# A change to a kernel

A Trainium2 kernel in Tile. Each change is traced through the code before it is run; then its result is given, and at the end why.

## The inputs

From the reference program:

~~~python
kernel_name = 'mk_adj_resnorm_d2_adj_512_b29884'
def setup_inputs(seed: int = 0):
    np.random.seed(seed)
    _w = jnp.asarray
    def _rec_inputs():
        import jax
        import jax.numpy as jnp
        _gk = jax.random.key(seed)
        x = -0.0005207 + 1.001 * jax.random.normal(jax.random.fold_in(_gk, 1), (4096, 512), jnp.float32)
        _a = jax.random.bernoulli(jax.random.fold_in(_gk, 2), 0.0078125, (4096, 4096))
        _af = _a.astype(jnp.float32)
        adj = _af
        return x, adj
    x, adj = _rec_inputs()
    def _L0_gnn_setup():
        import jax, jax.numpy as jnp
        import numpy as np
        N = 4096
        IN = 512
        D = 128
        H = 4
        SLOPE = 0.2
        NEG = -1e+30
        key = jax.random.key(seed)
        ks = jax.random.split(key, 8)
        stdv = 1.0 / np.sqrt(H * D)
        inputs = jax.random.normal(ks[0], (N, IN), jnp.float32)
        adjacency = jax.random.randint(ks[1], (N, N), 0, 2).astype(jnp.float32)
        weight = jax.random.uniform(ks[2], (IN, H * D), jnp.float32, -stdv, stdv)
        weight_u = jax.random.uniform(ks[3], (H, D, 1), jnp.float32, -1.0, 1.0)
        weight_v = jax.random.uniform(ks[4], (H, D, 1), jnp.float32, -1.0, 1.0)
        bias = jax.random.uniform(ks[5], (1, H * D), jnp.float32, -stdv, stdv)
        proj_w = jax.random.normal(ks[6], (IN, H * D), jnp.float32) * 0.02
        proj_b = jnp.zeros((H * D,), jnp.float32)
        return {'inputs': inputs, 'adjacency': adjacency, 'weight': weight, 'weight_u': weight_u, 'weight_v': weight_v, 'bias': bias, 'proj_w': proj_w, 'proj_b': proj_b}
    _L0_gnn_all = _L0_gnn_setup()
    _L0_gnn_in = {k: v for k, v in _L0_gnn_all.items() if k in ('weight', 'weight_u', 'weight_v', 'bias', 'proj_w', 'proj_b', )}
    del _L0_gnn_all
    def _L1_gnn_setup():
        import jax, jax.numpy as jnp
        import numpy as np
        N = 4096
        INPUT_DIM = 512
        KEY_DIM = 64
        OUT_DIM = 512
        N_HEADS = 8
        IDENTITY_BIAS = 0.01
        MASK_VAL = 1e+16
        def _xavier(key, shape, gain=np.sqrt(2.0)):
            std = gain * np.sqrt(2.0 / (shape[-2] + shape[-1]))
            return jax.random.normal(key, shape, dtype=jnp.float32) * np.float32(std)
        key = jax.random.key(seed)
        kx, ka, kk, kq, kv, ko = jax.random.split(key, 6)
        node_matrix = jax.random.normal(kx, (N, INPUT_DIM), dtype=jnp.float32)
        adjacency_matrix = jax.random.bernoulli(ka, 0.01, (N, N)).astype(jnp.float32)
        Wks = _xavier(kk, (N_HEADS, INPUT_DIM, KEY_DIM))
        Wqs = _xavier(kq, (N_HEADS, INPUT_DIM, KEY_DIM))
        Wvs = _xavier(kv, (N_HEADS, INPUT_DIM, KEY_DIM))
        Wo = _xavier(ko, (N_HEADS, KEY_DIM, OUT_DIM))
        return {'node_matrix': node_matrix, 'adjacency_matrix': adjacency_matrix, 'Wks': Wks, 'Wqs': Wqs, 'Wvs': Wvs, 'Wo': Wo}
    _L1_gnn_all = _L1_gnn_setup()
    _L1_gnn_in = {k: v for k, v in _L1_gnn_all.items() if k in ('Wks', 'Wqs', 'Wvs', 'Wo', )}
    del _L1_gnn_all
    return {
        "x": x,
        "adj": adj,
        "L0_gnn_weight": _L0_gnn_in["weight"],
        "L0_gnn_weight_u": _L0_gnn_in["weight_u"],
        "L0_gnn_weight_v": _L0_gnn_in["weight_v"],
        "L0_gnn_bias": _L0_gnn_in["bias"],
        "L0_gnn_proj_w": _L0_gnn_in["proj_w"],
        "L0_gnn_proj_b": _L0_gnn_in["proj_b"],
        "L1_gnn_Wks": _L1_gnn_in["Wks"],
        "L1_gnn_Wqs": _L1_gnn_in["Wqs"],
        "L1_gnn_Wvs": _L1_gnn_in["Wvs"],
        "L1_gnn_Wo": _L1_gnn_in["Wo"],
    }
~~~

## The kernel

This version passes the check below. Parts that the changes do not touch are left out, as marked.

~~~python
from contextlib import ExitStack
import concourse.bass as bass
import concourse.tile as tile
from concourse import mybir
from concourse.masks import make_identity
from concourse._compat import with_exitstack
F32 = mybir.dt.float32
BF16 = mybir.dt.bfloat16
I32 = mybir.dt.int32
F8 = mybir.dt.float8e4
AF = mybir.ActivationFunctionType
ALU = mybir.AluOpType
AX = mybir.AxisListType
DRAM = bass.MemoryType.DRAM
PSUM = bass.MemoryType.PSUM
P = 128
# ... lines 17 to 29 left out
    def at(self, steps, fn):
        self.todo.append((self.n + steps, fn))
    def step(self):
        self.n += 1
        due = [fn for n, fn in self.todo if n <= self.n]
        self.todo = [(n, fn) for n, fn in self.todo if n > self.n]
        for fn in due:
            fn()
# ... lines 38 to 57 left out
):
    nc = tc.nc
    N, D = x.shape
    H0, D0, _ = weight_u.shape
    H1, _, KD = wks.shape
    NT = N // P
    NG = NT // 4
    KC = D // P
    PW = 1024
    NP = N // PW
# ... lines 68 to 71 left out
    small = ctx.enter_context(tc.tile_pool(name="gsmall", bufs=3))
# ... lines 73 to 147 left out
                        "sums": small.tile([P, heads, NP], F32, name="sums"),
# ... lines 149 to 167 left out
    with tc.tile_pool(name="l0", bufs=1) as l0:
# ... lines 169 to 171 left out
        with tc.tile_pool(name="l0s", bufs=2) as sp, \
                tc.tile_pool(name="l0sp", bufs=2, space=PSUM) as ps:
# ... lines 174 to 198 left out
                    s_ps = ps.tile([P, D], F32, name="s_ps")
# ... lines 200 to 212 left out
                    base = sp.tile([P, D], F32, name="base")
# ... lines 214 to 223 left out
        with tc.tile_pool(name="l0w", bufs=2) as wp, \
                tc.tile_pool(name="l0r", bufs=LA + 2) as ring, \
                tc.tile_pool(name="l0p", bufs=1, space=PSUM) as ps:
# ... lines 227 to 261 left out
    with tc.tile_pool(name="l1", bufs=1) as l1:
# ... lines 263 to 266 left out
        with tc.tile_pool(name="l1s", bufs=2) as sp, \
                tc.tile_pool(name="l1sp", bufs=2, space=PSUM) as ps:
# ... lines 269 to 290 left out
                        nc.tensor.matmul(k_ps, w3["wk"][:, c, m * P:(m + 1) * P], xT[:, c, :],
                                         start=(c == 0), stop=(c == KC - 1))
# ... lines 293 to 295 left out
                        nc.tensor.matmul(q_ps, w3["wq"][:, c, m * P:(m + 1) * P], xT[:, c, :],
                                         start=(c == 0), stop=(c == KC - 1))
# ... lines 298 to 302 left out
                        nc.tensor.matmul(v_ps, xT[:, c, t * P:(t + 1) * P], w3["wv"][:, c, :],
                                         start=(c == 0), stop=(c == KC - 1))
                    nc.scalar.activation(v[:, 4 * g + t, :], v_ps, AF.Copy)
        with tc.tile_pool(name="l1w", bufs=2) as wp, \
                tc.tile_pool(name="l1r", bufs=LA + 2) as ring, \
                tc.tile_pool(name="l1p", bufs=1, space=PSUM) as ps:
# ... lines 309 to 337 left out
                s_ps = ps.tile([P, PW], F32, name="s_ps", bufs=2)
# ... lines 339 to 386 left out
):
    nc = tc.nc
    N, D = x.shape
    H0, D0, _ = weight_u.shape
    H1, _, KD = wks.shape
    NT = N // P
    G = 512
    NG = N // G
    GT = G // P
    KC = D // P
# ... lines 397 to 401 left out
    W = 1024
    NW = N // W
    WT = W // P
    CJ = 4
    NCJ = NT // CJ
# ... lines 407 to 409 left out
    SQ = 32
    NQ = P // SQ
    HG = G // 2
# ... lines 413 to 416 left out
    small = main.enter_context(tc.tile_pool(name="small", bufs=6))
# ... lines 418 to 471 left out
    def wait_by_tile(name, bufs, **kw):
        return tc.tile_pool(name=name, bufs=bufs, reuse_waits="tile", **kw)
# ... lines 474 to 476 left out
    xp = right.enter_context(tc.tile_pool(name="xp", bufs=2, space=PSUM, side="right"))
    later = Later()
    order = (1, 5, 2, 6, 7, 3, 4)
    of_weights = {5: ((1, 0), (1, 1), ALU.add), 6: (5, (0, 0), ALU.subtract),
                  7: ((0, 0), (1, 0), ALU.subtract), 3: ((0, 1), 6, ALU.subtract)}
    of_features = {5: ((0, 1), (0, 0), ALU.subtract), 6: ((1, 1), 5, ALU.subtract),
                   7: ((1, 1), (0, 1), ALU.subtract), 4: ((1, 0), 6, ALU.subtract)}
    plain_weights = {1: (0, 0), 2: (0, 1), 4: (1, 1), 7: (1, 0)}
    plain_features = {1: (0, 0), 2: (1, 0), 3: (1, 1)}
    with tc.tile_pool(name="l0", bufs=NG) as l0, \
            tc.tile_pool(name="l0t", bufs=NCJ) as adjT_p, \
            tc.tile_pool(name="l0w", bufs=2) as wp, \
            tc.tile_pool(name="op", bufs=6, space=PSUM) as op:
# ... lines 490 to 518 left out
        def load_fr(w, h):
            fr_t[w, h] = wp.tile([P, 2, W], F32, name="fr_t")
            src = fr_d[w]
# ... lines 522 to 547 left out
        with tc.tile_pool(name="l0s", bufs=2) as sp:
# ... lines 549 to 576 left out
            def factors(g, s4):
# ... lines 578 to 583 left out
                src = fs[g][:, 1].rearrange("p t h -> p h t")
                nc.scalar.activation(fr[:, 0], src, AF.Copy)
                nc.scalar.activation(fr[:, 1], src, AF.Exp, scale=1.0 - SLOPE)
                flat = fs[g].rearrange("p k t h -> p k (t h)")
# ... lines 588 to 592 left out
                for h in range(H0):
                    dst = s4[:, h] if h else s0
# ... lines 595 to 598 left out
                def rest():
# ... lines 600 to 603 left out
                    dst = fr_d[g * G // W][:, :, r0:r0 + G].rearrange(
# ... lines 605 to 611 left out
            beside = {}
# ... lines 613 to 622 left out
            early = {5: lambda: signs(0, 0, 0), 8: lambda: front(0, 0, 0), 9: lambda: front(0, 0, 1),
# ... lines 624 to 639 left out
            def combine_w(engine, kind, which):
# ... lines 641 to 644 left out
                for i in which:
                    dst, a, b = of[i]
# ... lines 647 to 654 left out
            x_s, sb = {}, {}
            def room(tag):
                if tag == "y_sb":
                    return sp.tile([P, G // SQ, P], F32, name="y_sb", bufs=3).rearrange(
# ... lines 659 to 693 left out
            tiles, base = {}, {}
# ... lines 695 to 703 left out
            def product(g, s4, kind, i):
                if i in (1, 5, 6, 7):
                    tiles[kind, i] = op.tile([P, G], F32, name="o_ps")
                out = tiles[kind, {2: 1, 3: 5, 4: 7}.get(i, i)]
                more = i in (2, 3, 4)
                xb, wb = x_of(g, i), w_of(kind, i)
                for t in range(2):
                    for c in range(2):
                        nc.tensor.matmul(out[:, t * HD:(t + 1) * HD], xb[:, c, t * P:(t + 1) * P],
                                         wb[:, c, :], start=not more and t == 0 and c == 0,
                                         stop=c == 1, skip_group_check=True)
                if i == 1:
                    if kind == "b":
                        for n in range(2):
                            base[n] = sp.tile([P, 2, D], F32, name="base", bufs=3)
                    elif g == NG - 1:
                        places = room("y_sb").rearrange("p s c r -> p s (c r)")
                        sb.update({("s", 1): places[:, 0], ("s", 5): places[:, 1],
                                   ("b", 1): places[:, 2], ("b", 5): places[:, 3]})
                    else:
                        sb.update({("s", 1): room("z"), ("s", 5): room("z"),
                                   ("b", 1): room("az"), ("b", 5): room("az")})
                u2, p5 = sb[kind, 1], sb[kind, 5]
                last = block_of(kind, s4, 1, 1)
                if i in (1, 5):
                    nc.scalar.activation(sb[kind, i], out, AF.Copy)
                elif i == 2:
                    nc.scalar.activation(block_of(kind, s4, 0, 0), as_block(out, kind), AF.Copy)
                elif i == 6:
                    nc.vector.tensor_tensor(u2, out, u2, op=ALU.add)
                elif i == 7:
                    nc.vector.tensor_tensor(last, as_block(out, kind), as_block(u2, kind),
                                            op=ALU.add)
                    nc.gpsimd.tensor_tensor(last, last, as_block(p5, kind), op=ALU.add)
                else:
                    n, m = (0, 1) if i == 3 else (1, 0)
                    nc.vector.tensor_tensor(block_of(kind, s4, n, m), as_block(out, kind),
                                            as_block(u2, kind), op=ALU.add)
                if kind == "b" and i in (3, 4):
                    n = (3, 4).index(i)
                    engine = nc.vector if g == NG - 1 else nc.gpsimd
                    engine.tensor_tensor(base[n], base[n],
                                            bb[:, None, :].to_broadcast([P, 2, D]), op=ALU.add)
                    later.at(1, lambda t=base[n]: nc.sync.dma_start(
                        base_d[g][:, 2 * n:2 * n + 2, :], t))
# ... lines 749 to 769 left out
            uv_ps = [xp.tile([P, H0, D0], F32, name="x_ps") for _ in range(2)]
            usual = [(kind, i) for i in (1, 5, 2, 6, 7, 3, 4) for kind in ("s", "b")]
            begin = [(kind, i) for kind in ("s", "b") for i in (1, 2, 5, 6, 7, 3, 4)]
            end = [(kind, i) for kind in ("s", "b") for i in (1, 5, 2, 6, 7, 3, 4)]
            for g in range(NG):
                fs[g] = l0.tile([P, 2, GT, H0], F32, name="f")
                s4 = sp.tile([P, H0, GT, W0], F32, name="s4")
                plan = end if g == NG - 1 else usual if g else begin
                todo = {}
                for k, (i, wait, n, m) in enumerate(
                        ((2, 1, 0, 0), (3, 0, 0, 1), (7, 3, 1, 1), (4, 0, 1, 0))):
                    todo.setdefault(plan.index(("s", i)) + wait if g else 7 + k, []).append((n, m))
                for k, (kind, i) in enumerate(plan):
# ... lines 783 to 799 left out
                    first = 0 if g else 10
# ... lines 801 to 813 left out
        turn_p = right.enter_context(wait_by_tile("turn", 2, side="right"))
        wk = turn_p.tile([P, KC, H1, KD], F32, name="wk", bufs=1)
# ... lines 816 to 834 left out
        def block(w, m, c):
            return w.rearrange("p c h k -> p c (h k)")[:, 2 * c:2 * c + 2,
                                                       m * D // 2:(m + 1) * D // 2]
        with wait_by_tile("l0v", 2) as vp:
            pools[1] = vp, vp
            def beside_unit(w, h, j):
# ... lines 841 to 855 left out
                if w + 1 < NW:
                    for c in range(NCJ):
                        first, step = (48, 8) if w else (50, 8)
# ... lines 859 to 871 left out
                elif NT <= u < NT + KC * NQ:
                    load_w(wk, wks, (u - NT) // NQ, (u - NT) % NQ)
                elif u == NT + KC * NQ + CJ:
                    nc.vector.tensor_tensor(wk_low, block(wk, 1, 0), block(wk, 1, 1), op=ALU.add)
                elif u >= 2 * NT and u % CJ == 0:
# ... lines 877 to 883 left out
            def finish(w, h, o):
# ... lines 885 to 887 left out
                def invert(k):
                    width = min(BK, WT - k * BK)
                    den = small.tile([P, BK], F32, name="den")
                    nc.vector.tensor_scalar(den[:, 0:width], o[k][:, 0:width, D0], 1e-30, None,
                                            op0=ALU.max)
                    rinv[k] = small.tile([P, BK], F32, name="rinv")
                    nc.vector.reciprocal(rinv[k][:, 0:width], den[:, 0:width])
                def divide(t):
                    k, b = t // BK, t % BK
                    nc.scalar.activation(agg_t[w][:, t, h, :], o[k][:, b, 0:D0], AF.Copy,
                                         scale=rinv[k][:, b:b + 1])
                for k in range(len(o)):
                    later.at(2, lambda k=k: invert(k))
                for t in range(WT):
                    later.at(4 + t, lambda t=t: divide(t))
                    if h == H0 - 1:
                        later.at(5 + t, lambda t=t: add_base(w, t))
                        later.at(10 + 5 * t // 2 if w + 1 < NW else 12 + 2 * t,
                                 lambda t=t: close(w, t))
            def add_base(w, t):
                i = w * WT + t
                nc.gpsimd.dma_start(agg_t[w][:, t].rearrange("p h d -> p (h d)"),
                                    base_d[i // GT][:, i % GT, :], accum_op=ALU.add)
            def close(w, t):
# ... lines 912 to 914 left out
                def normalise():
                    nc.scalar.activation(y, y, AF.Identity, bias=nb, scale=rs)
                    nc.sync.dma_start(x1_d[i // GT][i % GT * P:(i % GT + 1) * P, :], y)
                later.at(5 if w + 1 < NW else 6, normalise)
            for n, (w, h, j) in enumerate(steps):
# ... lines 920 to 922 left out
                if j == 0:
                    o_t[w, h] = [op.tile([P, G], F32, name="o_ps")[:, 0:BK * W0].rearrange(
                        "p (b d) -> p b d", b=BK) for _ in range((WT + BK - 1) // BK)]
                o = o_t[w, h]
                p = p_t.pop((w, h, j))
                s = sup[w * H0 + h, j // GT][:, j % GT, :]
                for t in range(WT):
                    nc.tensor.matmul(o[t // BK][:, t % BK, :], p[:, t * P:(t + 1) * P], s,
                                     start=(j == 0 and t % BK == 0), stop=(j == NT - 1),
                                     skip_group_check=True)
                if j == NT - 1:
                    finish(w, h, o_t.pop((w, h)))
                later.step()
            for _ in range(2 + WT):
                later.step()
    with wait_by_tile("l1", 1) as l1, wait_by_tile("l1a", 2) as lp, \
            wait_by_tile("l1p", 3, space=PSUM) as ps:
        wo_sb = l1.tile([P, KC, D], F32, name="wo_sb")
        nc.scalar.dma_start(wo_sb, wo.rearrange("(c a) k e -> (a k) c e", a=HP))
        kt, vt, qt, at, mdt, pt, pw, q_sum, o_t, o_sb, on_t = ({} for _ in range(11))
        def load_adjT(w, c):
            at[w, c] = lp.tile([P, CJ, W], F8, name="adjT1", bufs=NCJ + 3)
            nc.sync.dma_start(at[w, c], adjT_d[w][c])
        def mask(g, j):
            r = g * G % W
            return at[g * G // W, j // CJ][:, j % CJ, r:r + G]
        def finish_md(g, t):
            if t == 0:
                mdt[g] = lp.tile([P, GT, G], F32, name="md", bufs=1)
            nc.scalar.activation(mdt[g][:, t, :], mask(g, g * GT + t), AF.Copy)
            d = mdt[g][:, t, t * P:(t + 1) * P]
            nc.gpsimd.affine_select(out=d, in_=d, compare_op=ALU.not_equal, base=0,
                                    fill=1.0100501670841679, pattern=[[-1, P]],
                                    channel_multiplier=1)
        def load_kv(g, m, c):
            kt[g, m, c] = lp.tile([P, 2 * G], F32, name="k_sb", bufs=3)
            nc.sync.dma_start(kt[g, m, c], k_d[m][c].rearrange("p a r -> p (a r)"))
            vt[g, m, c] = lp.tile([P, CH, P], F32, name="v_sb", bufs=3)
            nc.sync.dma_start(vt[g, m, c], v_d[m][c])
        def load_q(g, m):
            qt[g, m] = lp.tile([P, G], F32, name="q_sb")
            nc.sync.dma_start(qt[g, m], q_d[m][g])
        def score(g, m, j):
            s = ps.tile([P, HP, G], F32, name="s_ps")
            a = j % CH * P
            k = kt[g, m, j // CH]
            for c in range(0, P, MS):
                for e in range(HP):
                    r = slice(e * KD, (e + 1) * KD)
                    nc.tensor.matmul(s[c:c + MS, e, :], k[r, a + c:a + c + MS],
                                     qt[g, m][r, :], start=True, stop=True)
            return s
        first = {}
        with wait_by_tile("l1s", 2) as sp:
            wq = sp.tile([P, KC, H1, KD], F32, name="wq", bufs=1)
            wv = sp.tile([P, KC, H1, KD], F32, name="wv", bufs=1)
            def load_all(dst, src):
                for c in range(KC):
                    for a in range(NQ):
                        load_w(dst, src, c, a)
            load_all(wq, wqs)
            def spare():
                return lp.tile([P, 2, 2, D // 2], F32, name="adjT1", bufs=NCJ + 3)
            wk_s, wq_s = [spare()], [spare() for _ in range(2)]
            wk_s = {5: wk_low, 6: wk_s[0][:, 0], 3: wk_s[0][:, 1], 7: block(wk, 1, 0)}
# ... lines 988 to 997 stand in the diff
                engine.tensor_tensor(sums[i], a, c, op=op)
# ... lines 999 to 1019 stand in the diff
                            for r in range(2):
                                for c in range(2):
                                    nc.tensor.matmul(
                                        half[:, r, :],
                                        x[:, c, (2 * n + r) * P:(2 * n + r + 1) * P], a[:, c, :],
                                        start=not more and r == 0 and c == 0, stop=c == 1,
                                        skip_group_check=True)
                        else:
                            for c in range(2):
# ... lines 1029 to 1034 stand in the diff
                        nc.scalar.activation(dst[:, k * n:(k + 1) * n], src, AF.Copy)
                def store(c, queue=nc.sync):
                    for n in range(2):
                        m, g = 2 * (int(c[0]) - 1) + n, 2 * pair + int(c[1]) - 1
                        if kind == "v":
                            queue.dma_start(
                                v_d[m][g // 2][:, g % 2 * GT:(g % 2 + 1) * GT, :],
                                out[c].rearrange("p (t d) -> p t d", t=GT)[
                                    :, :, n * P:(n + 1) * P])
                        else:
                            queue.dma_start(k_d[m][g // 2][:, g % 2, :] if kind == "k"
# ... lines 1046 to 1069 stand in the diff
                    elif i == 5:
                        copy(p5, t[i])
                    elif i == 2:
# ... lines 1073 to 1096 stand in the diff
                def bring(n):
                    load_x1(*halves[n], turn_p if pair % 2 else sp)
                def turn(n):
# ... lines 1100 to 1149 stand in the diff
        right.close()
        with wait_by_tile("l1w", 2) as wp, wait_by_tile("l1o", 1, space=PSUM) as op:
            NB = 3
            later = Later()
            pairs = [(g, m) for g in range(NG) for m in range(NP1)]
            units = [(g, m, j) for g, m in pairs for j in range(NT)]
            index = {u: n for n, u in enumerate(units)}
            diagonal = {index[g - 1, NP1 - 1, 0] + (g + 1) * GT + t: (g, t)
                        for g in range(1, NG) for t in range(GT)}
            def loads(u):
                n = index[u]
                g, m, j = u
                if j % CH == 0:
                    if n + CH < len(units):
                        g1, m1, j1 = units[n + CH]
                        if j1 == 0:
                            load_q(g1, m1)
                        if (g1, m1, j1 // CH) not in kt:
                            load_kv(g1, m1, j1 // CH)
                if m == NP1 - 1 and (g + 1) * G % W == 0 and g + 1 < NG and j % CJ == 0:
                    for c in ((0, 1) if j == 0 else (j // CJ + 1,) if j // CJ + 1 < NCJ else ()):
                        load_adjT((g + 1) * G // W, c)
                if n in diagonal:
                    finish_md(*diagonal[n])
            def scores(g, m, j):
                loads((g, m, j))
                return first[index[g, m, j]] if index[g, m, j] in first else score(g, m, j)
            def weigh(g, m, j, s):
                if index[g, m, j] not in first:
                    nc.scalar.activation(s, s, AF.Exp, scale=float(KD) ** -0.5)
                p = wp.tile([P, HP, G], F32, name="p1", bufs=18)
                keep = mdt[g][:, j % GT, :] if j // GT == g else mask(g, j)
                nc.vector.tensor_tensor(p, s, keep[:, None, :].to_broadcast([P, HP, G]),
                                        op=ALU.mult)
                pt[g, m, j] = pw[g, m, j] = p
            def add_up(g, m, j):
                if j % 2 == 0:
                    return
                a, b = pt.pop((g, m, j - 1)), pt.pop((g, m, j))
                i, n = j // 2, NT // 2
                at_end = (g, m) == pairs[-1]
                def first():
                    q_sum[g, m] = wp.tile([P, HP, G], F32, name="q_sum")
                    nc.gpsimd.tensor_tensor(q_sum[g, m], a, b, op=ALU.add)
                def add(p):
                    q = q_sum[g, m]
                    nc.gpsimd.tensor_tensor(q, q, p, op=ALU.add)
                if i == 0:
                    later.at(1, first)
                elif at_end and i >= n - 5:
                    last_sum.extend((a, b))
                elif i % 8 == 7:
                    later.at(2, lambda: add(a))
                    later.at(3, lambda: add(b))
                else:
                    later.at(2, lambda: nc.gpsimd.dma_start(a, b, accum_op=ALU.add))
                    later.at(5, lambda: add(a))
            last_sum = []
            def products(g, m, j):
# ... lines 1209 to 1211 left out
                p = pw.pop((g, m, j))
                v = vt[g, m, j // CH]
                for n in range(2):
                    r = slice(n * MS, (n + 1) * MS)
                    for e in range(HP):
                        c = slice(e * KD, (e + 1) * KD)
                        nc.tensor.matmul(o[c, n, :], v[r, j % CH, c], p[r, e, :],
                                         start=(j == 0), stop=(j == NT - 1))
            def all_sums(qs, s):
                for n, q in enumerate(qs):
                    for c in range(0, P, MA):
                        nc.tensor.matmul(s[c:c + MA, :], ones[:, 0:MA], q[:, c // KD, :],
                                         start=(n == 0), stop=(n == len(qs) - 1))
            GH = G // 2
            def places():
                return [(c, c // KD, slice(c // MA % 2 * GH, (c // MA % 2 + 1) * GH))
# ... lines 1228 to 1232 left out
            def divide(g, m, s):
                if m == 0:
                    on_t[g] = wp.tile([P, NP1, G], F32, name="on")
                n = index[g, m, 0] // NT
                den = wp.tile([P, GH], F32, name="den_h", bufs=1)
                nc.scalar.activation(den, s[:, 0:GH], AF.Copy, accum_out=total[:, n:n + 1])
                rh = wp.tile([P, GH], F32, name="r_h", bufs=1)
                r = wp.tile([P, G], F32, name="r1", bufs=1)
                def spread(c, e, half):
                    for a in range(e * KD, (e + 1) * KD, MA):
                        nc.scalar.activation(r[a:a + MA, half], rh[c:c + MA, :], AF.Copy)
                def rest():
                    nc.scalar.activation(den, rh, AF.Copy, accum_out=most[:, n:n + 1])
                    nc.gpsimd.tensor_tensor(on_t[g][:, m, :], o_sb.pop((g, m)), r, op=ALU.mult)
# ... lines 1247 to 1249 left out
                for t in range(GH // P):
                    later.at(1 + t, lambda t=t: invert(t))
                for k, place in enumerate(places()):
                    later.at(3 + k // 2, lambda place=place: spread(*place))
                later.at(6, rest)
            def divide_at_once(g, m, s):
                n = index[g, m, 0] // NT
                r = wp.tile([P, G], F32, name="r1", bufs=1)
                o = o_sb.pop((g, m))
                for t in range(GT):
# ... lines 1260 to 1262 left out
                for src, sums in ((s, total), (r, most)):
# ... lines 1264 to 1272 left out
            def close1(g, t, s, wait=4):
# ... lines 1274 to 1280 left out
                later.at(wait, normalise)
# ... lines 1282 to 1286 left out
            last, y_t = [], {}
            def step(batch, extra_sum, extra_tile, wait=4):
                got = [scores(*u) for u in batch]
                if extra_tile and extra_tile not in y_t:
                    load_y(*extra_tile)
                if extra_sum or extra_tile:
                    extra = ps.tile([P, HP, G], F32, name="s_ps")
                if extra_sum:
                    half_sums(q_sum.pop(extra_sum), extra[:, 0, :])
                if extra_tile:
                    project(*extra_tile, extra[:, 1, :])
                for u, su in zip(batch, got):
                    weigh(*u, su)
                if extra_tile:
                    close1(*extra_tile, extra[:, 1, :], wait)
                if extra_sum:
                    divide(*extra_sum, extra[:, 0, :])
                for u in batch:
                    add_up(*u)
                for g, m, j in last:
                    products(g, m, j)
                for g, m, j in last:
                    if j == NT - 1:
                        o_sb[g, m] = wp.tile([P, G], F32, name="o_sb")
                        o = o_t.pop((g, m))
                        nc.scalar.activation(o_sb[g, m], o[:, 0, :], AF.Copy)
                        nc.vector.tensor_tensor(o_sb[g, m], o_sb[g, m], o[:, 1, :], op=ALU.add)
                last[:] = batch
                later.step()
            for n, (g, m) in enumerate(pairs):
                for js in per_pair if n + 1 < len(pairs) else last_pair:
                    whole = len(js) == NB
# ... lines 1319 to 1328 left out
            y_ps = ps.tile([P, HP, G], F32, name="s_ps")
            den_ps = ps.tile([P, HP, G], F32, name="s_ps")
# ... lines 1331 to 1359 left out
def kernel(**inputs):
# ... lines 1361 to 1366 left out
    arrays, args = {}, []
    for name in _INS:
        a = _np.ascontiguousarray(inputs[name])
        arrays[f"in_{name}_dram"] = a
        args.append(nc.dram_tensor(f"in_{name}_dram", a.shape, _mybir.dt.from_np(a.dtype), kind="ExternalInput").ap())
    for i, (shape, dtype) in enumerate(_OUTS):
        dt = _mybir.dt.from_np(_np.dtype(dtype))
        args.append(nc.dram_tensor(f"out_{i}_dram", shape, dt, kind="ExternalOutput").ap())
# ... lines 1375 to 1379 left out
~~~

## The check

Each version is built for the chip and then run in the instruction-level simulator with its race detector on. The run must end, and the outputs must be finite and agree with the reference within bounds. A version can fail by a data race, a semaphore race, a deadlock, NaN or inf, wrong values, a read of memory that it has not written, or a refusal by the build. The simulator fills memory that was never written with NaN and refuses most reads of bytes that still belong to an earlier tile. Tile gives a tile its slot at its first write; tiles of one tag take their slots in the order in which the code first writes them, while other ready work may be reordered; a deadlock over slots is found when the kernel is built.

## Change 1, to the kernel above

~~~diff
--- before.py
+++ after.py
@@ -988,10 +988,48 @@
             wq_s = {5: wq_s[0][:, 0], 6: wq_s[0][:, 1], 3: wq_s[1][:, 0], 7: block(wq, 1, 0)}
             wv_s = {i: sp.tile([P, 2, D // 2], F32, name=f"wv_s{i}", bufs=1) for i in (5, 6, 3)}
             wv_s[7] = block(wv, 1, 0)
-            x_s = {i: spare().rearrange("p a b r -> p (a b r)").rearrange(
-                "p (c r) -> p c r", c=2) for i in of_features}
+            deep = (1, 5, 6, 7)
+            def flat():
+                return spare().rearrange("p a b r -> p (a b r)")
+            x_s, x2_s = {}, {}
+            for i in (1, 5, 6, 7, 4):
+                if i in deep:
+                    x2_s[i] = flat().rearrange("p (i r) -> p i r", i=4)
+                if i in (5, 6, 4):
+                    x_s[i] = flat().rearrange("p (c r) -> p c r", c=2)
+            abs_ = flat().rearrange("p (i r) -> p i r", i=2)
+            w2_s = {n: sp.tile([P, len(deep), 3, P], F32, name=f"w2_s{n}", bufs=1)
+                    for n in ("k", "q", "v")}
             def features(pair, c, n):
                 return xTs[2 * pair + n][:, 2 * c:2 * c + 2, :]
+            def of_x(pair, i):
+                if i in plain_features:
+                    return features(pair, *plain_features[i])
+                return features(pair, 0, 1) if i == 7 else x_s[i]
+            def of_w(w, sums, i):
+                return block(w, *plain_weights[i]) if i in plain_weights else sums[i]
+            def of_w2(kind, w, sums, i, k):
+                if k in plain_weights or k == 7:
+                    m, c = plain_weights.get(k, (1, 0))
+                    return of_w(w, sums, i)[:, c, m * P:(m + 1) * P]
+                return w2_s[kind][:, deep.index(i), (5, 6, 3).index(k), :]
+            def of_x2(pair, i, k):
+                if k in plain_features:
+                    c, n = plain_features[k]
+                    return of_x(pair, i)[:, c, n * HG:(n + 1) * HG]
+                return x2_s[i][:, (5, 6, 7, 4).index(k), :]
+            def combine_weights2(engine, kind, w, sums, i):
+                for k in (5, 6, 7, 3):
+                    a, c, op = of_weights[k]
+                    a, c = (of_w2(kind, w, sums, i, n) if isinstance(n, int) else
+                            of_w(w, sums, i)[:, n[1], n[0] * P:(n[0] + 1) * P] for n in (a, c))
+                    engine.tensor_tensor(of_w2(kind, w, sums, i, k), a, c, op=op)
+            def combine_features2(engine, pair, i):
+                for k in (5, 6, 7, 4):
+                    a, c, op = of_features[k]
+                    a, c = (of_x2(pair, i, n) if isinstance(n, int) else
+                            of_x(pair, i)[:, n[0], n[1] * HG:(n[1] + 1) * HG] for n in (a, c))
+                    engine.tensor_tensor(of_x2(pair, i, k), a, c, op=op)
             def combine_weights(engine, w, sums, i):
                 a, c, op = of_weights[i]
                 a, c = (sums[k] if isinstance(k, int) else block(w, *k) for k in (a, c))
@@ -999,21 +1037,23 @@
             def combine_features(engine, pair, i):
                 a, c, op = of_features[i]
                 a, c = (x_s[k] if isinstance(k, int) else features(pair, *k) for k in (a, c))
-                engine.tensor_tensor(x_s[i], a, c, op=op)
+                engine.tensor_tensor(of_x(pair, i), a, c, op=op)
             def take_out(name):
                 return lp.tile([P, 2 * G], F32, name=name, bufs=3)
-            def gemm(w, sums, kind, pair, beside):
+            def gemm(w, sums, kind, pair, beside, deep=()):
                 last = kind == "v" and pair == NG // 2 - 1
                 out = {}
                 for n, c in enumerate(("11", "22", "12", "21")):
                     out[c] = take_out("k_sb" if n % 2 else "v_sb")
-                u2, p5 = (sp.tile([P, 2 * G], F32, name=n, bufs=2) for n in ("u2", "p5"))
+                u2, p5 = (sp.tile([P, 2 * G], F32, name=n, bufs=1) for n in ("u2", "p5"))
                 def new():
                     return [ps.tile([P, HP, G], F32, name="s_ps").rearrange("p e r -> p (e r)")]
-                def product(i, t, more=False):
-                    a = block(w, *plain_weights[i]) if i in plain_weights else sums[i]
-                    x = features(pair, *plain_features[i]) if i in plain_features else x_s[i]
-                    for n in range(2):
+                def spread():
+                    return [xp.tile([P, GT, P], F32, name="x_ps").rearrange("p t r -> p (t r)")
+                            for _ in range(2)]
+                def product(i, t, more=False, ns=range(2)):
+                    a, x = of_w(w, sums, i), of_x(pair, i)
+                    for n in ns:
                         half = t[0][:, n * G:(n + 1) * G] if len(t) == 1 else t[n]
                         if kind == "v":
                             half = half.rearrange("p (t d) -> p t d", t=2)
@@ -1029,6 +1069,15 @@
                                 nc.tensor.matmul(half, a[:, c, n * P:(n + 1) * P], x[:, c, :],
                                                  start=not more and c == 0, stop=c == 1,
                                                  skip_group_check=True)
+                def small(i, k, dst, start):
+                    a, x = of_w2(kind, w, sums, i, k), of_x2(pair, i, k)
+                    if kind == "v":
+                        for r in range(2):
+                            nc.tensor.matmul(dst[:, r * P:(r + 1) * P], x[:, r * P:(r + 1) * P], a,
+                                             start=start and r == 0, stop=True,
+                                             skip_group_check=True)
+                    else:
+                        nc.tensor.matmul(dst, a, x, start=start, stop=True, skip_group_check=True)
                 def copy(dst, t):
                     n = 2 * G // len(t)
                     for k, src in enumerate(t):
@@ -1046,24 +1095,70 @@
                                               else q_d[m][g], out[c][:, n * G:(n + 1) * G])
                 def pool(dst, a, c, op):
                     nc.gpsimd.tensor_tensor(dst, a, c, op=op)
-                def add(dst, t):
+                def add(dst, t, base):
                     n = 2 * G // len(t)
                     for k, src in enumerate(t):
                         part = slice(k * n, (k + 1) * n)
-                        nc.vector.tensor_tensor(dst[:, part], src, u2[:, part], op=ALU.add)
-                t = {}
-                for i in order:
-                    if i == (7 if last else 1 if kind == "k" and pair == 0 else 0):
-                        t[i] = [xp.tile([P, GT, P], F32, name="x_ps").rearrange(
-                            "p t r -> p (t r)") for _ in range(2)]
-                    elif i in (1, 5, 6, 7):
-                        t[i] = new()
+                        nc.vector.tensor_tensor(dst[:, part], src, base[:, part], op=ALU.add)
+                def shape(a):
+                    return a.rearrange("p (t d) -> p t d", t=2) if kind == "v" else a
+                def part(a, n, r):
+                    if kind == "v":
+                        return a.rearrange("p (t d) -> p t d", t=GT)[:, 2 * r:2 * r + 2,
+                                                                    n * P:(n + 1) * P]
+                    return a[:, n * G + r * HG:n * G + (r + 1) * HG]
+                def sum_(dst, a, c):
+                    nc.vector.tensor_tensor(dst, a, c, op=ALU.add)
+                held = {}
+                def begin(i, dst, base):
+                    t = new()[0]
+                    q = [t[:, k * HG:(k + 1) * HG] for k in range(4)]
+                    for k, at, start in ((1, 0, True), (5, 1, False), (6, 3, True), (7, 2, False)):
+                        small(i, k, q[at], start)
+                    ab = abs_[:, (1, 5, 6, 7).index(i) % 2]
+                    nc.scalar.activation(ab, t[:, 0:G], AF.Copy)
+                    v2, p5s = ab[:, 0:HG], ab[:, HG:G]
+                    if base is None:
+                        sum_(v2, q[3], v2)
+                        sum_(part(dst, 1, 1), shape(q[2]), shape(v2))
+                    else:
+                        sum_(q[3], q[3], v2)
+                        if kind == "v":
+                            both, b = (a.rearrange("p (r t d) -> p r t d", r=2, t=2)[:, :, :, P:]
+                                       for a in (dst, base))
+                            sum_(both, b, shape(q[3])[:, None].to_broadcast([P, 2, 2, P]))
+                            sum_(part(dst, 0, 1), shape(q[3]), part(base, 0, 1))
+                        else:
+                            both, b = (a[:, HG:].rearrange("p (k r) -> p k r", k=3)
+                                       for a in (dst, base))
+                            sum_(both, b, q[3][:, None].to_broadcast([P, 3, HG]))
+                        sum_(part(dst, 1, 1), shape(q[2]), part(dst, 1, 1))
+                    pool(part(dst, 1, 1), part(dst, 1, 1), shape(p5s), ALU.add)
+                    held[i] = t, q, v2, dst, base
+                def end(i):
+                    t, q, v2, dst, base = held.pop(i)
+                    for k, at in ((2, 0), (3, 1), (4, 2)):
+                        small(i, k, q[at], False)
+                    if base is None:
+                        nc.scalar.activation(part(dst, 0, 0), shape(q[0]), AF.Copy)
+                    else:
+                        sum_(part(dst, 0, 0), shape(q[0]), part(base, 0, 0))
+                    if kind == "v":
+                        for at, n, r in ((1, 0, 1), (2, 1, 0)):
+                            sum_(part(dst, n, r), shape(q[at]),
+                                 shape(v2) if base is None else part(dst, n, r))
+                    else:
+                        src, to = t[:, HG:3 * HG], dst[:, HG:3 * HG]
+                        if base is None:
+                            src, to = (a.rearrange("p (k r) -> p k r", k=2) for a in (src, to))
+                            sum_(to, src, v2[:, None].to_broadcast([P, 2, HG]))
+                        else:
+                            sum_(to, src, to)
+                def whole(i):
+                    if i in (1, 5, 6, 7):
+                        t[i] = spread() if i == 1 and kind == "k" and pair == 0 else new()
                     else:
                         t[i] = t[{2: 1, 3: 5, 4: 7}[i]]
-                    if i == 4 and last:
-                        for n in range(3):
-                            first[n] = score(0, 0, n)
-                            nc.scalar.activation(first[n], first[n], AF.Exp, scale=float(KD) ** -0.5)
                     product(i, t[i], more=i in (2, 3, 4))
                     if i == 1:
                         copy(u2, t[i])
@@ -1073,24 +1168,64 @@
                         copy(out["11"], t[i])
                         store("11")
                     elif i == 6:
-                        add(u2, t[i])
+                        add(u2, t[i], u2)
                     elif i == 7:
-                        add(out["22"], t[i])
+                        add(out["22"], t[i], u2)
                         pool(out["22"], out["22"], p5, ALU.add)
                         later.at(1, lambda: store("22"))
+                    else:
+                        c = "12" if i == 3 else "21"
+                        add(out[c], t[i], u2)
+                        store(c)
+                def halved(i, phase):
+                    if phase == 0:
+                        begin(i, {1: u2, 5: p5, 6: u2, 7: out["21"]}[i], u2 if i in (6, 7) else None)
+                        return
+                    if phase == 1:
+                        end(i)
+                    if i == 6:
+                        pool(out["12"], u2, p5, ALU.add)
+                    elif i == 7:
+                        pool(out["22"], out["21"], p5, ALU.add)
+                        later.at(1, lambda: store("22"))
+                    elif i == 2:
+                        t = new()
+                        product(2, t)
+                        add(out["11"], t, u2)
+                        store("11")
                     elif i == 3:
-                        add(out["12"], t[i])
+                        t = new()
+                        product(3, t)
+                        add(out["12"], t, out["12"])
                         store("12")
-                    elif last:
-                        copy(out["21"], t[i])
+                    elif i == 4 and last:
+                        t = spread()
+                        product(4, t, ns=(0,))
+                        for n in range(3):
+                            first[n] = score(0, 0, n)
+                            nc.scalar.activation(first[n], first[n], AF.Exp,
+                                                 scale=float(KD) ** -0.5)
+                        product(4, t, ns=(1,))
+                        copy(u2, t)
                         pool(out["21"], out["21"], u2, ALU.add)
                         store("21", nc.gpsimd)
+                    elif i == 4:
+                        t = new()
+                        product(4, t)
+                        add(out["21"], t, out["21"])
+                        store("21")
+                t = {}
+                plan = ((1, 0), (5, 0), (1, 1), (5, 1), (2, 2), (6, 0), (7, 0), (6, 1), (3, 2),
+                        (7, 1), (4, 2)) if deep else [(i, 2) for i in order]
+                for i, phase in plan:
+                    if deep:
+                        halved(i, phase)
                     else:
-                        add(out["21"], t[i])
-                        store("21")
-                    for fn in beside.get(i, []):
-                        fn()
-                    later.step()
+                        whole(i)
+                    if phase:
+                        for fn in beside.get(i, []):
+                            fn()
+                        later.step()
             for pair in range(NG // 2):
                 more = pair + 1 < NG // 2
                 halves = [(2 * pair + 2 + n // 2, n % 2) for n in range(4)] if more else []
@@ -1100,50 +1235,59 @@
                     for c in range(KC):
                         turn_x1(*halves[n], c)
                 beside = {}
+                def beside_at(n, fn, *args):
+                    beside.setdefault(n, []).append(lambda: fn(*args))
                 if pair == 0:
                     combine_features(nc.vector, 0, 5)
                     for n, i in ((1, 6), (5, 7), (2, 3)):
-                        beside.setdefault(n, []).append(
-                            lambda i=i: combine_weights(nc.vector, wk, wk_s, i))
+                        beside_at(n, combine_weights, nc.vector, wk, wk_s, i)
                     for n, i in ((1, 6), (5, 7), (2, 4)):
-                        beside.setdefault(n, []).append(
-                            lambda i=i: combine_features(nc.vector, 0, i))
+                        beside_at(n, combine_features, nc.vector, 0, i)
                     for i, n in ((5, 7), (6, 7), (7, 3), (3, 4)):
-                        beside.setdefault(n, []).append(
-                            lambda i=i: combine_weights(nc.gpsimd, wq, wq_s, i))
+                        beside_at(n, combine_weights, nc.gpsimd, wq, wq_s, i)
+                    beside_at(4, load_all, wv, wvs)
+                elif pair == 1:
+                    for n, i in ((1, 1), (5, 5), (2, 6), (3, 7)):
+                        beside_at(n, combine_weights2, nc.vector, "q", wq, wq_s, i)
                 if more:
                     for k, n in ((5, 0), (7, 1)):
-                        beside.setdefault(k, []).append(lambda n=n: bring(n))
-                if pair == 0:
-                    beside.setdefault(4, []).append(lambda: load_all(wv, wvs))
-                gemm(wk, wk_s, "k", pair, beside)
+                        beside_at(k, bring, n)
+                gemm(wk, wk_s, "k", pair, beside, deep if pair else ())
                 beside = {}
                 if pair == 0:
                     for i, n in ((5, 5), (6, 2), (7, 6), (3, 7)):
-                        beside.setdefault(n, []).append(
-                            lambda i=i: combine_weights(nc.gpsimd, wv, wv_s, i))
+                        beside_at(n, combine_weights, nc.gpsimd, wv, wv_s, i)
+                    for n, i in ((2, 1), (6, 5), (7, 6), (3, 7)):
+                        beside_at(n, combine_weights2, nc.vector, "k", wk, wk_s, i)
+                    for n, i in ((1, 1), (5, 5), (2, 6), (6, 7)):
+                        beside_at(n, combine_features2, nc.gpsimd, 0, i)
+                    for n, i in ((3, 5), (3, 1), (4, 6), (4, 7)):
+                        beside_at(n, combine_weights2, nc.gpsimd, "v", wv, wv_s, i)
                 if more:
                     for k, fn, n in ((1, turn, 0), (5, turn, 1), (5, bring, 2), (6, bring, 3),
                                      (4, turn, 2)):
-                        beside.setdefault(k, []).append(lambda fn=fn, n=n: fn(n))
+                        beside_at(k, fn, n)
                 else:
-                    for c in range(3):
-                        load_adjT(0, c)
+                    load_adjT(0, 0)
                     load_q(0, 0)
-                gemm(wq, wq_s, "q", pair, beside)
+                gemm(wq, wq_s, "q", pair, beside, deep if pair else ())
                 beside = {}
                 if more:
-                    beside[1] = [lambda: turn(3)]
-                    for i, n in ((5, 5), (6, 6), (7, 7), (4, 4)):
-                        beside.setdefault(n, []).append(
-                            lambda i=i: combine_features(nc.vector, pair + 1, i))
+                    beside_at(1, turn, 3)
+                    for i, n in ((5, 5), (6, 6), (7, 2), (4, 4)):
+                        beside_at(n, combine_features, nc.vector, pair + 1, i)
+                    for i, n in ((1, 5), (5, 2), (6, 3), (7, 7)):
+                        beside_at(n, combine_features2, nc.gpsimd, pair + 1, i)
                 else:
-                    beside[5] = [lambda: load_kv(0, 0, 0)]
-                    beside[2] = [lambda: [load_adjT(0, c) for c in range(3, NCJ - 2)],
-                                 lambda: [finish_md(0, t) for t in range(GT)]]
-                    beside[7] = [lambda: load_kv(0, 0, 1),
-                                 lambda: [load_adjT(0, c) for c in range(NCJ - 2, NCJ)]]
-                gemm(wv, wv_s, "v", pair, beside)
+                    beside_at(5, load_kv, 0, 0, 0)
+                    for c in range(1, 4):
+                        beside_at(5, load_adjT, 0, c)
+                    for t in range(GT):
+                        beside_at(6, finish_md, 0, t)
+                    beside_at(3, load_kv, 0, 0, 1)
+                    for c in range(4, NCJ):
+                        beside_at(7, load_adjT, 0, c)
+                gemm(wv, wv_s, "v", pair, beside, deep)
                 xTs.pop(2 * pair)
                 xTs.pop(2 * pair + 1)
             later.flush()
~~~

### Trace

1. Hunks in diff order.
 - First: x_s becomes three spare tiles (5, 6, 4), x2_s four, abs_ one, all tag "adjT1"; w2_s adds three [P,4,3,128] tiles. of_x(7) now aliases features(pair,0,1). The second-level combine functions are added.
 - Second: u2 and p5 go from bufs=2 to bufs=1; spread() is added; of_w and of_x enter product.
 - Third: small(), a product with 128-deep contraction into a 256-column quarter.
 - Fourth: begin/end split one level-one product into two phases, with dst and base buffers in SBUF.
 - Fifth: halved() and the plan tuple with phases 0, 1, 2.
 - Sixth: beside lists are re-keyed; gemm gets `deep` for pair ≥ 1, and always for v; load_adjT is moved.

2. Slots of "adjT1". bufs=NCJ+3 with NT=32, CJ=4, so NCJ=8 and 11 slots. Spares: wk_s 1, wq_s 2, x2_s 4, x_s 3, abs_ 1: 11. Each is 2·2·256·4 = 4096 B, and an adjacency tile is 4·1024·1 = 4096 B. load_adjT(0,0) comes after the last gemm k, the last reader of wk_s[0]. Chunks 1 to 3 at beside 5 of the last v find both wq_s tiles and x2_s[1] finished, since end(1) precedes. Chunks 4 to 7 at beside 7 need x2_s[5], x_s[5], x2_s[6], x_s[6], all read by then. finish_md(0,t) masks j=0..3, chunk 0, already loaded. No slot cycle appears.

3. Space. w2_s adds 3·6144 = 18432 B; u2 and p5 give back 8192 B. Net growth is 10240 B per partition. Some of the allocation is in omitted lines, so no total can be formed.

4. In-place weights. of_w2 for k=7 returns sub-block (1,0) of the level-one operand and overwrites it. Does any level-one combination still need that operand? For v, combine_weights runs at 5, 2, 6, 7 of gemm q in pair 0, and `((3, 5), (3, 1), (4, 6), (4, 7))` run at the later keys 3 and 4. For k they run in gemm q of pair 0, after the whole gemm k. For q they run in gemm k of pair 1, after the whole gemm q of pair 0. All precede the deep use and follow the last whole use.

5. In-place features. of_x(pair,7) overwrites (0,1), which plain_features lacks; feature 5, the other reader, is formed earlier. During gemm v, the deep steps with nonzero phase run 1, 5, 2, 6, 3, 7, 4. New x_s[5] at 5 follows end(5); new 7 at 2; new x_s[6] at 6 follows end(6); new 4 follows product 4. x2_s[1] at 5, [5] at 2, [6] at 3, [7] at 7 each follow the matching end.

6. PSUM flags. t is 1024 fp32 per partition, two banks. q[0], q[1] share one, q[2], q[3] the other. k=1 starts the first bank at q[0]; k=5 without start then overwrites q[1], its bits clear. k=6 starts the second at q[3]; k=7 overwrites q[2]. end adds k=2, 3, 4 onto q[0], q[1], q[2] without start. The Trainium skill's PSUM page permits one start per bank with disjoint columns, which is this pattern. For v only r==0 of the starting product starts.

7. Operand legality. sum_ has one PSUM input in each call: q[3] with SBUF v2, q[3] broadcast with SBUF base, q[2] with SBUF dst. The fp32 write to q[3] is allowed. pool touches only SBUF. Three s_ps slots cover two held products plus one new.

8. Algebra with base None (i=1, 5). v2 = P1+P6, part(1,1) = q[2]+v2+p5s; end gives q[0], q[1]+v2 and q[2]+v2. These are the four right quarters.

9. Algebra with base u2. In `begin(6)`, u2[:,256:1024] receives base plus U2 of product 6; part(1,1) also gets q[2] and p5s and is final. Quarters (0,1) and (1,0) still lack q[1] and q[2], and (0,0) lacks q[0]. `end(6)` adds these: `sum_(to, src, to)` on u2[:,256:768].

10. Is u2 complete when product 7 reads it? The plan has `(6, 0), (7, 0), (6, 1), (3, 2), (7, 1)`. At (7,0), begin is called with dst out["21"] and base u2, and `sum_(both, b, q[3][:, None].to_broadcast([P, 3, HG]))` reads u2[:,256:1024] then. In traced order end(6) is two entries away from begin(6), after this read; the dependency tracker keeps it as a write after a read. So out21[:,256:768] holds u2 without product 6's q[1] and q[2].

11. Could end(7) make this good? It unpacks `t, q, v2, dst, base = held.pop(i)`, its own PSUM tile, and runs `sum_(to, src, to)` with that tile alone. It rereads base only for part(0,0), by then complete. halved(7,1) forms out["22"] from out["21"]+p5, and product 4 adds only itself. The terms are never added. Quarters (0,1) and (1,0) of both outputs are wrong. The v branch reads the same unfinished parts: (1,0) through `P:` and part(0,1). out["12"] is taken after end(6) and stays right.

12. Size of the error. Wks and Wqs have std sqrt(2)·sqrt(2/576) ≈ 0.083, and the input is normalised to about 1, so K and Q entries are about 1.9. The missing P5+P3 of product 6 has eight sub-terms; each has three weight and three feature parts over 128 rows, about 0.94·3 = 2.8, so the whole is about 8. It covers all 64 dims of a head within an affected 128-row block, for the same node halves in Q and K.

13. Consequence. From pair 1 on both operands are affected. A score is near sqrt(64)·8·8 = 512 in spread, times 64^-0.5 = 64. The code takes `AF.Exp` with no maximum subtracted; fp32 exp overflows above about 88, some 1.4 spreads. Affected entries are in the millions, so inf appears in s.

14. Name checks: small, part, begin, end and spread are local to gemm; part as a slice is local to add. No other fault was found.

15. Forecast: the unfinished u2 read is certain on every schedule. It would be wrong values, but the unguarded exponent should overflow on the way before any comparison, so NaN or inf is the likelier first sight. The unseen SBUF total is a lesser risk.

Verdict before the run: it produces NaN or inf (chance of passing: 4 in 100).

### Result

The version deadlocked.

~~~text
DeadlockException: Deadlock detected!
Tile k_sb_11306 (needed by I-11459, InstTensorTensor from kernel.py::1097) is waiting for a slot of tag 'k_sb' (without tag= or offset=, a tile's tag is its name) of pool 'l1a' (bufs=3); all of that tag's slots are held by k_sb_11308, k_sb_11355, k_sb_11446.
Tile s_ps_11520 (needed by I-11521, InstMatmult from kernel.py::972) is waiting for a slot of tag 's_ps' (without tag= or offset=, a tile's tag is its name) of pool 'l1p' (bufs=3); all of that tag's slots are held by s_ps_11476, s_ps_11482, s_ps_11488.
If the tiles on a line above must be live at the same time, raise bufs= for their tag or give some of them another tag.
  line 1519, in kernel: with _tile.TileContext(nc) as tc:
~~~

## Trying a fix

In the last gemm v, `pool` at line 1097 makes the first write of out["22"], k_sb_11306. The three slots hold out["21"] (k_sb_11308), written since (7, 0), and, likely, the key tiles of `load_kv(0, 0, 0)` and `beside_at(3, load_kv, 0, 0, 1)`. Key 3 now precedes (7, 1). out["21"] is an operand of that pool, and the key tiles serve later scores, so no slot comes free. s_ps_11520 waits downstream, behind the three `first` scores. The second key load must follow the stores of out["22"] and out["21"]: key 4 supplies that without another buffer. Steps 9 to 11 hold too: (7, 0) reads u2 before (6, 1) completes it. Moving (6, 1) ahead of (7, 0) mends that separate fault.

~~~diff
--- before.py
+++ after.py
@@ -1216,5 +1216,5 @@
                         store("21")
                 t = {}
-                plan = ((1, 0), (5, 0), (1, 1), (5, 1), (2, 2), (6, 0), (7, 0), (6, 1), (3, 2),
+                plan = ((1, 0), (5, 0), (1, 1), (5, 1), (2, 2), (6, 0), (6, 1), (7, 0), (3, 2),
                         (7, 1), (4, 2)) if deep else [(i, 2) for i in order]
                 for i, phase in plan:
@@ -1285,5 +1285,5 @@
                     for t in range(GT):
                         beside_at(6, finish_md, 0, t)
-                    beside_at(3, load_kv, 0, 0, 1)
+                    beside_at(4, load_kv, 0, 0, 1)
                     for c in range(4, NCJ):
                         beside_at(7, load_adjT, 0, c)
~~~

The k_sb order becomes first key load, out["21"], out["22"], second key load; only the last needs a reused slot, and store("22") precedes it in the code. The v_sb order needs only the slot of the stored out["11"]. Product 7 now starts from a complete u2, and no beside key changes its place. Left over are the unseen SBUF total and a possible slot or rounding fault that the deadlock hid; a pass is likelier than not. Chance of passing: 80 in 100.

The patched version passed the check.

The run confirms that both edits together close the deadlock and give right values; neither edit was tested alone, and the patched version was not run on a chip. The patch cures the fault. It gives up a phase of overlap between products 6 and 7, and the second load's earlier place. "must follow the stores" is false: following out["22"]'s first write suffices, so key 7 would also do. "only the last needs a reused slot" is false: earlier tiles reuse slots of gemm q's outputs, and the same goes for the `v_sb` sentence. That the held `s_ps` slots lie downstream is inferred: the message lists the holders, not what their last uses wait for, and some of the lines between are left out.

## Why change 1 failed

Tiles of one tag get their slots in the order of their first writes. An instruction cannot take a further slot if that slot can come free only after the instruction itself. The rule comes from the stated slot order and the message. The original kernel wrote out["22"] at product 7, before its second load.

The second fault's rule: a read placed before an update gets the value from before it, and dependency tracking keeps that order.

On a chip. The build stops while the instructions are being ordered, so no program exists and nothing reaches a chip.

The trace in hindsight. No step visited tag `k_sb`. Step 2 counted "adjT1", step 7 counted `s_ps`, and step 14 closed with "No other fault was found". Listing first writes against `bufs=3` would have shown four tiles, with the fourth's producer reading one of the holders.

The finding of steps 10 and 11 stands on the code. It was not run, because the build stopped first. Step 15 and the verdict were false: they put NaN or inf first and named the SBUF total as the lesser risk, because the slots of `k_sb` had not been counted. The NaN estimate was not run either. The patched version does not have this second fault: its plan puts (6,1) before (7,0). Its pass also shows that the feared SBUF total fits.

To carry over. When a change reorders prefetches or delays an output's first write, list the first writes of every tag shared by outputs and prefetched tiles, and check whether, for the instruction that needs one slot more than `bufs`, every holder can come free only after it. A holder that it reads itself is one such case; the other holders must be followed to their last uses too.
